# A change to a kernel

A Trainium2 kernel in raw Bass. Each change is traced through the code before it is run; then its result is given, and at the end why.

## The inputs

The reference program's inputs, by name, type and shape:

~~~text
L0_attn_u: float32 [2, 512, 256]
L0_attn_in_proj_kernel: float32 [256, 1288]
L0_attn_conv1d_weight: float32 [768, 4]
L0_attn_conv1d_bias: float32 [768]
L0_attn_dt_bias: float32 [8]
L0_attn_A_log: float32 [8]
L0_attn_D: float32 [8]
L0_attn_norm_weight: float32 [512]
L0_attn_out_proj_kernel: float32 [512, 256]
L0_ffn_in_gamma: float32 [256]
L0_ffn_in_beta: float32 [256]
L0_ffn_agg_w: float32 [256, 256]
L0_ffn_agg_b: float32 [256]
L0_ffn_pn_gamma: float32 [256]
L0_ffn_pn_beta: float32 [256]
L0_ffn_d1_w: float32 [256, 1024]
L0_ffn_d1_b: float32 [1024]
L0_ffn_d2_w: float32 [1024, 256]
L0_ffn_d2_b: float32 [256]
L0_ffn_bc_w: float32 [256, 256]
L0_ffn_bc_b: float32 [256]
L0_ffn_gate_w: float32 [256, 256]
L0_ffn_gate_b: float32 [256]
L0_ffn_out_gamma: float32 [256]
L0_ffn_out_beta: float32 [256]
~~~

## The kernel

This version passes the check below. Parts that the changes do not touch are left out, as marked.

~~~python
from contextlib import ExitStack
import concourse.bass as bass
from concourse import mybir
F32 = mybir.dt.float32
BF16 = mybir.dt.bfloat16
F32R = mybir.dt.float32r
AX = mybir.AxisListType
ALU = mybir.AluOpType
ACT = mybir.ActivationFunctionType
P = 128
def macaron_program(nc: bass.Bass, a, out):
    NB, L, D = a["u"].shape
    KT = D // P
    NT = NB * L // P
    NC = L // P
    DI, CW = a["out_proj"].shape[0], a["conv_w"].shape[1]
    NH = a["D"].shape[0]
    HD = DI // NH
    CD = a["conv_w"].shape[0]
    CT = CD // P
# ... lines 21 to 25 left out
    LAST = [NC * (b + 1) - 1 for b in range(NB)]
    ORDER = LAST + [i for i in range(NT) if i not in LAST]
    EPS_LN, EPS_FFN = 1e-5, 1e-6
    with ExitStack() as ctx:
        def sb(name, shape, dt=F32):
            return ctx.enter_context(nc.sbuf_tensor(name, shape, dt))
        def sem(name):
# ... lines 33 to 37 left out
        bank = [x[:, :] for x in banks]
# ... lines 39 to 46 left out
        S_more = sb("S_more", [P, 2, DI])
        yd = sb("yd", [P, 2, DI])
        ident = sb("ident", [P, P])
# ... lines 50 to 56 stand in the diff
        w_in = sb("w_in", [P, 2, KT, NI], F32R)
        w_out = sb("w_out", [P, XT, D])
# ... lines 59 to 63 left out
        conv_w = sb("conv_w", [P, CT, CW])
# ... lines 65 to 67 left out
        head_par = sb("head_par", [P, 3, NH])
        ROWS = [[("in_gamma", KT), ("in_beta", KT), ("agg_b", KT), ("pn_gamma", KT), ("pn_beta", KT)],
                [("d2_b", KT), ("d1_b", HT), ("norm_w", XT), ("conv_b", CT)]]
        row_at, n_rows = {}, [0, 0]
        for g, group in enumerate(ROWS):
# ... lines 73 to 120 left out
        ident_b = sb("ident_b", [P, P], BF16)
# ... lines 122 to 140 left out
        xc = sb("xc", [P, CT, NB * L])
# ... lines 142 to 149 left out
        N64 = NT * NH
        dtv = sb("dtv", [P, NT, NH])
        dtn = sb("dtn", [P, NT, NH])
        dte = sb("dte", [P, NT, NH])
        dtl = sb("dtl", [P, NT, NH])
# ... lines 155 to 177 stand in the diff
        xt = sb("xt", [P, NT, DI])
        w_rest = [xt[:, 2 * q:2 * q + 2, :].rearrange("p t n -> p (t n)") for q in range(4)]
# ... lines 180 to 186 left out
        ld_xl, ld_agg, ld_gate, ld_bc, ld_aff, ld_head, ld_in, ld_conv, ld_out = map(
            sem, "ld_xl ld_agg ld_gate ld_bc ld_aff ld_head ld_in ld_conv ld_out".split())
        ld_rows = [sem(f"ld_rows{g}") for g in range(2)]
        ld_x = [sem(f"ld_x{b}") for b in range(NB)]
        ld_d = [sem(n) for n in ("ld_d1_first", "ld_d1_second", "ld_d2_first", "ld_d2_second")]
        consts_zeroed, consts_done, gamma_ready, beta_ready, out_scaled = map(
            sem, "consts_zeroed consts_done gamma_ready beta_ready out_scaled".split())
        rows_T, cols_ready = map(sem, "rows_T cols_ready".split())
        bn_done, ag_done, ve_done, rstd_done, nb_done, nb_in_done, xn_first, xn_mamba, xn2_done, xnn_done = map(
            sem, "bn_done ag_done ve_done rstd_done nb_done nb_in_done xn_first xn_mamba xn2_done xnn_done".split())
        last_ve_done, last_rstd_done = map(sem, "last_ve_done last_rstd_done".split())
        xnT_ps, xnT_done, gate_ps, sg_done = map(sem, "xnT_ps xnT_done gate_ps sg_done".split())
        w_in_hi, w_in_lo, xnT_hi, xnT_lo = map(sem, "w_in_hi w_in_lo xnT_hi xnT_lo".split())
        xnT2_ps, xnT2_done, gate2_ps, sg2_done = map(sem, "xnT2_ps xnT2_done gate2_ps sg2_done".split())
        w_hi, w_left, w_mid, w_lo = map(sem, "w_hi w_left w_mid w_lo".split())
        centre_done, d2b_done, warm_done = map(sem, "centre_done d2b_done warm_done".split())
        xl_ps, xl_done, beta_in_done, xg_done = map(sem, "xl_ps xl_done beta_in_done xg_done".split())
        last_ps, agg_ps, c0_done, th0_done, mean0_ps, mu_done = map(
            sem, "last_ps agg_ps c0_done th0_done mean0_ps mu_done".split())
        th_done, sq_done, sq_left, sq_lo, t_left, t_lo, mean_ps, moments_done, m2_done, vs_done, rs_done, nmrs_done, c1b_done = map(
            sem, "th_done sq_done sq_left sq_lo t_left t_lo mean_ps moments_done m2_done vs_done rs_done nmrs_done c1b_done".split())
        c1_ps, gW_done, c1_done, h_ps, hs_done, hb_done, gelu_done, h_left, h_lo = map(
            sem, "c1_ps gW_done c1_done h_ps hs_done hb_done gelu_done h_left h_lo".split())
        d2_ps, rep_done, bc_ps, bc_b_done = map(sem, "d2_ps rep_done bc_ps bc_b_done".split())
        ob_done, o_done, og_done, xb_first, xb_done, x_done = map(sem, "ob_done o_done og_done xb_first xb_done x_done".split())
        dt_ps, dt_v, dt_n, dt_e, dt_l, dt_done, ea_done, dA_done, cs_ps, cs_done, rest_done, exps_done, wd_done = map(
            sem, "dt_ps dt_v dt_n dt_e dt_l dt_done ea_done dA_done cs_ps cs_done rest_done exps_done wd_done".split())
# ... lines 214 to 222 stand in the diff
            sem, "y_ps yoff_ps yo_done yd_done xo_done u_done ss_done se_done sr_done".split())
        uT_ps, uT_done, out_ps, x2_done, stored = map(
            sem, "uT_ps uT_done out_ps x2_done stored".split())
# ... lines 226 to 230 left out
        def every_partition(v):
            return as_row(v).to_broadcast([P, v.shape[0]])
# ... lines 233 to 237 left out
        TURN_WITH = {CT + 2 + i: i for i in range(NC)}
        z_bank = lambda n: 6 + n % 2
        Z_ORDER = ORDER
# ... lines 241 to 243 left out
        def offs(p):
            return sum(i % NC > 0 for i in ORDER[:p])
# ... lines 246 to 248 left out
        def _(sp):
# ... lines 250 to 263 left out
            sp.dma_start(rows_gate_b, as_row(a["gate_b"]).to_broadcast([2, D])).then_inc(ld_gate, 16)
# ... lines 265 to 270 left out
            sp.dma_start(rows_bc_b, as_row(a["bc_b"]).to_broadcast([2, D])).then_inc(ld_bc, 16)
# ... lines 272 to 279 left out
        def _(pool):
# ... lines 281 to 286 left out
            pool.affine_select(out=ident[:, :], in_=ident[:, :], compare_op=ALU.not_equal, fill=1.0, base=0,
                               pattern=[[-1, P]], channel_multiplier=1).then_inc(consts_done, 1)
            pool.affine_select(out=tri[:, :], in_=tri[:, :], compare_op=ALU.is_ge, fill=0.0, base=0,
                               pattern=[[1, P]], channel_multiplier=-1).then_inc(consts_done, 1)
            pool.affine_select(out=after[:, :], in_=after[:, :], compare_op=ALU.is_gt, fill=0.0, base=0,
                               pattern=[[-1, P]], channel_multiplier=1).then_inc(consts_done, 1)
# ... lines 293 to 301 left out
            def add_beta(x, part):
                pool.wait_ge(beta_ready, 1)
                pool.tensor_tensor(x[:, part, :], x[:, part, :],
                                   bet[:, :].unsqueeze(1).to_broadcast([P, part.stop - part.start, D]), ALU.add).then_inc(xb_done, 1)
            pool.wait_ge(consts_done, 3)
# ... lines 307 to 317 left out
            def add_xn(g):
                pair = slice(2 * g, 2 * g + 2)
                pool.wait_ge(ob_done, 2 * g + 2)
                pool.tensor_tensor(o[:, pair, :], o[:, pair, :], xn[:, pair, :], ALU.add).then_inc(o_done, 1)
# ... lines 322 to 328 left out
            ln_rstd(OUT1[2])
            ln_rstd(MAMBA[1])
# ... lines 331 to 346 stand in the diff
            def x_dt(p):
                i = ORDER[p]
# ... lines 349 to 354 left out
            def x_D(p):
                if p >= 2:
                    pool.wait_ge(yd_done, p - 1)
                per_head(xD[:, p % 2, :], xt[:, ORDER[p], :], head_par[:, 2, :]).then_inc(xD_done, 1)
            pool.wait_ge(ld_out, 16)
# ... lines 360 to 380 stand in the diff
                if ORDER[p] % NC > 0:
                    pool.wait_ge(yo_done, offs(p) + 1)
                    pool.wait_ge(xD_done, p + 1)
                    pool.tensor_tensor(xD[:, p % 2, :], xD[:, p % 2, :], yo[:, p % 2, :], ALU.add).then_inc(xo_done, 1)
                if p + 1 < NT:
                    x_dt(p + 1)
                    x_D(p + 1)
# ... lines 388 to 395 stand in the diff
                        pool.wait_ge(last_ve_done, p)
                        inv_root(last_rstd[:, p - 1:p], last_ve[:, p - 1:p], 1).then_inc(last_rstd_done, 1)
                pool.wait_ge(se_done, p + 1)
                inv_root(sr[:, ORDER[p]:ORDER[p] + 1], se[:, ORDER[p]:ORDER[p] + 1], 1).then_inc(sr_done, 1)
            def last_beta(p):
                pool.wait_ge(xn2_done, p + 1)
                add_beta(x_sb[2], slice(ORDER[p], ORDER[p] + 1))
            def add_xn2(g):
                for p in (2 * g, 2 * g + 1):
                    i = ORDER[p]
                    pool.wait_ge(ob_done, NT + p + 1)
                    pool.tensor_tensor(o[:, i, :], o[:, i, :], xn[:, i, :], ALU.add).then_inc(o_done, 1)
# ... lines 408 to 420 left out
        def _(act):
# ... lines 422 to 426 left out
            def turn(r, g):
# ... lines 428 to 430 left out
                act.activation(dst[:, :, 2 * P * g:2 * P * (g + 1)], bank[n % 2].rearrange("p (t n) -> p t n", t=KT),
                               ACT.Copy).then_inc(done, 1)
            def gate(i):
                act.wait_ge(gate_ps, i + 1)
                act.activation(sg[:, i, :], bank[(2, 3, 6, 7)[i % 4]][:, 0:D], ACT.Tanh, scale=0.5).then_inc(sg_done, 1)
# ... lines 436 to 440 left out
            def hi(q):
                act.wait_ge(ld_d[q], 16)
                if q < KT:
                    act.wait_ge(cols_ready, 1)
                    act.activation(part(q, 0), raw[q], ACT.Identity, scale=col("pn_gamma")[:, q:q + 1]).then_inc(w_hi, 1)
                else:
                    act.activation(part(q, 0), raw[q], ACT.Copy).then_inc(w_hi, 1)
            def mid(q):
                act.wait_ge(w_left, 2 * (q + 1))
                act.activation(part(q, 1), w_rest[q], ACT.Copy).then_inc(w_mid, 1)
            def in_hi(t):
                act.wait_ge(ld_in, 16)
                act.activation(w_in[:, 0, t, :], raw_in[:, t, :], ACT.Copy).then_inc(w_in_hi, 1)
            def first_pair(g):
                at = bn_before[g]
                act.wait_ge(nb_in_done, g + 1)
                for n, i in enumerate(PAIR[g]):
                    act.activation(xn[:, i, :], x_sb[0][:, i, :], ACT.Identity, bias=nb_in[:, i:i + 1], scale=rstd[:, at + n:at + n + 1])\
# ... lines 459 to 466 stand in the diff
            hi(2)
            mid(0)
# ... lines 469 to 501 left out
            def tap0(n):
                b, ct = divmod(n, CT)
                act.wait_ge(proj_ps, n + 1)
                if n >= 3:
                    act.wait_ge(xc_done, n - 2)
                act.activation(cv[:, n % 3, :], bank[(2, 3, 4)[n % 3]], ACT.Identity,
                               bias=col("conv_b")[:, ct:ct + 1], scale=conv_w[:, ct, CW - 1:CW]).then_inc(tap0_done, 1)
# ... lines 509 to 516 left out
            def silu(n):
                b, ct = divmod(n, CT)
                act.wait_ge(conv_done, (CW - 1) * (n + 1))
                act.activation(xc[:, ct, b * L:(b + 1) * L], cv[:, n % 3, :], ACT.Silu).then_inc(xc_done, 1)
            def decays():
                act.wait_ge(rest_done, 2)
# ... lines 523 to 528 left out
            def evac_x(i):
                act.wait_ge(xt_ps, i + 1)
                act.activation(xt[:, i, :], bank[i % 2], ACT.Copy).then_inc(xt_done, 1)
# ... lines 532 to 536 left out
            normalise_pair(3)
            def exp_seg(p):
                act.wait_ge(seg_ready, p + 1)
# ... lines 540 to 551 stand in the diff
            turn(1, 3)
            for n in range(1, NB * CT):
                silu(n - 1)
                if n + 1 < NB * CT and n not in (5, 8):
                    tap0(n + 1)
                if n == 4:
# ... lines 558 to 563 stand in the diff
                if n in TURN_WITH:
                    evac_x(TURN_WITH[n])
            for i in range(NC, NT):
                evac_x(i)
# ... lines 568 to 574 stand in the diff
                    act.wait_ge(out_ps, p - 1)
                act.activation(uT[:, p % 2, :, :].rearrange("p t n -> p (t n)"), bank[0], ACT.Copy).then_inc(uT_done, 1)
            def evac_xnT2(p):
                i = ORDER[p]
# ... lines 579 to 581 left out
                act.activation(xnT2[:, p % 2, :, :], bank[0][:, 0:D].rearrange("p (t n) -> p t n", t=KT), ACT.Copy)\
                   .then_inc(xnT2_done, 1)
            def gate2(p):
                act.wait_ge(gate2_ps, p + 1)
                act.activation(sg[:, ORDER[p], :], bank[1][:, 0:D], ACT.Tanh, scale=0.5).then_inc(sg2_done, 1)
            for p in range(NT):
                i = ORDER[p]
# ... lines 589 to 591 left out
                    evac_u(p - 1)
                if p in STEP_AT:
# ... lines 594 to 601 stand in the diff
                act.activation(usq, yd[:, p % 2, :], ACT.Square, accum_out=ss[:, i:i + 1]).then_inc(ss_done, 1)
                if p >= 2:
# ... lines 604 to 609 left out
        def _(pe):
            pe.wait_ge(consts_done, 3)
            pe.wait_ge(ld_xl, all_of(NB))
            pe.transpose(bank[5][:, AT_IN:AT_IN + NB * KT], xl, ident[0:NB * KT, 0:NB * KT]).then_inc(xl_ps, 1)
            def turn_rows(g):
                pe.wait_ge(ld_rows[g], all_of(len(ROWS[g])))
                pe.transpose(bank[g][:, 0:n_rows[g]], rows[g], ident[0:n_rows[g], 0:n_rows[g]]).then_inc(rows_T, 1)
            def turn(r, g):
# ... lines 618 to 620 left out
                elif n >= 2:
# ... lines 622 to 771 left out
            def project(n):
# ... lines 773 to 780 left out
                for t in range(KT):
                    for w, x in PARTS:
                        last = pe.matmul(bank[(2, 3, 4)[n % 3]], w_in[:, w, t, DI + ct * P:DI + (ct + 1) * P], xnT[:, x, t, b * L:(b + 1) * L],
                                         start=(t == 0 and w + x == 0), stop=(t == KT - 1 and w == 1))
                last.then_inc(proj_ps, 1)
            def gate_z(n):
# ... lines 787 to 790 left out
                for t in range(KT):
                    for x, w in PARTS:
                        last = pe.matmul(bank[z_bank(n)], xnT[:, x, t, i * P:(i + 1) * P], w_in[:, w, t, 0:DI],
                                         start=(t == 0 and w + x == 0), stop=(t == KT - 1 and x == 1))
                last.then_inc(z_ps, 1)
            def sums():
                pe.wait_ge(dA_done, 1)
                moving = dA[:, :, :].rearrange("p t h -> p (t h)")
                pe.matmul(bank[5][:, 0:N64], tri[:, :], moving, start=True, stop=True)
                pe.matmul(bank[5][:, N64:2 * N64], ones[:, :], moving, start=True, stop=True).then_inc(cs_ps, 1)
            def turn_x(i):
                pe.wait_ge(xc_done, CT * (i // NC + 1) - 1)
                if i >= 2:
                    pe.wait_ge(xt_done, i - 1)
                for t in range(XT):
                    last = pe.transpose(bank[i % 2][:, t * P:(t + 1) * P], xc[:, t, i * P:(i + 1) * P], ident[:, :])
                last.then_inc(xt_ps, 1)
# ... lines 808 to 814 stand in the diff
            def new_state(n):
                pe.wait_ge(xw_done, n + 1)
                pe.wait_ge(Bt_done, n + 1)
                if n >= 2:
                    pe.wait_ge(S_done, n - 1)
                else:
# ... lines 821 to 841 stand in the diff
                    turn(1, 2 + n)
                if n in DT_WITH:
                    dt_products(DT_WITH[n])
                if n == CT + 1:
                    sums()
                if n in Z_WITH:
# ... lines 848 to 853 stand in the diff
            turn_x(NC)
            new_state(2)
# ... lines 856 to 859 left out
                new_state(STATES.index(i - 1))
            def b_by_c(p):
# ... lines 862 to 871 stand in the diff
                if i % NC > 0:
                    pe.wait_ge(S_done, STATES.index(i - 1) + 1)
# ... lines 874 to 880 left out
            def within_chunk(p):
                pe.wait_ge(M_done, p + 1)
# ... lines 883 to 887 left out
                for h in range(NH):
                    last = pe.matmul(bank[6][:, h * HD:(h + 1) * HD], M[:, p % 2, h, :], xdt[:, p % 2, h * HD:(h + 1) * HD],
                                     start=True, stop=True)
                last.then_inc(y_ps, 1)
            def turn_u(p):
# ... lines 893 to 895 left out
                elif p == 1:
                    pe.wait_ge(uT_done, 1)
                for t in range(XT):
                    last = pe.transpose(bank[0][:, t * P:(t + 1) * P], yd[:, p % 2, t * P:(t + 1) * P], ident[:, :])
# ... lines 900 to 910 left out
            def turn_xn2(p):
                i = ORDER[p]
                pe.wait_ge(xn2_done, p + 1)
                pe.wait_ge(uT_done, min(p + 2, NT))
                for t in range(KT):
                    last = pe.transpose(bank[0][:, t * P:(t + 1) * P], xn[:, i, t * P:(t + 1) * P], ident[:, :])
                last.then_inc(xnT2_ps, 1)
# ... lines 918 to 924 stand in the diff
                    pe.matmul(bank[1][:, 0:D], xnT2[:, p % 2, t, :], w_gate[:, t, :], start=(t == 0), stop=False)
                pe.matmul(bank[1][:, 0:D], ones_r[:, :], gate_b_parts[:, :], start=False, stop=True).then_inc(gate2_ps, 1)
# ... lines 927 to 960 left out
        def _(dve):
            def ln_stats(k, src, wait):
# ... lines 963 to 971 left out
                dve.tensor_scalar(ve[:, at:bn_before[k + 1]], mv[:, at:bn_before[k + 1], 1], LN_EPS[k], None, ALU.add).then_inc(ve_done, 1)
# ... lines 973 to 976 left out
            def without_high(q, at, to):
                dve.wait_ge(w_hi, q + 1)
                if q < KT:
                    dve.scalar_tensor_tensor(out=w_rest[q][:, at:to], in0=raw[q][:, at:to], scalar=col("pn_gamma")[:, q:q + 1],
                                             in1=part(q, 0)[:, at:to], op0=ALU.mult, op1=ALU.subtract).then_inc(w_left, (to - at) // 512)
                else:
                    dve.tensor_tensor(w_rest[q][:, at:to], raw[q][:, at:to], part(q, 0)[:, at:to], ALU.subtract).then_inc(w_left, (to - at) // 512)
            def low(q, at, to):
                dve.wait_ge(w_mid, q + 1)
                dve.tensor_tensor(part(q, 2)[:, at:to], w_rest[q][:, at:to], part(q, 1)[:, at:to], ALU.subtract).then_inc(w_lo, (to - at) // 512)
# ... lines 987 to 992 left out
            def centring():
                dve.wait_ge(consts_done, 3)
                dve.tensor_copy(ident_b[:, :], ident[:, :]).then_inc(centre_done, 1)
                dve.tensor_tensor(centre[:, 0, :], ident[:, :], avg[:, :], ALU.subtract).then_inc(centre_done, 1)
                dve.tensor_scalar(centre[:, 1, :], avg[:, :], -1.0, None, ALU.mult).then_inc(centre_done, 1)
                dve.tensor_copy(centre[:, 2, :], avg[:, :]).then_inc(centre_done, 1)
            def last_columns():
# ... lines 1000 to 1003 left out
                dve.tensor_tensor(xc_col[:, :, :], xcol[:, :, :], over_t(bank[5][:, AT_MEAN:AT_MEAN + NB]), ALU.subtract).then_inc(xl_done, 1)
# ... lines 1005 to 1008 left out
                dve.tensor_copy(xg[:, :, NB:NB + 1], col("in_beta").unsqueeze(2)).then_inc(beta_in_done, 1)
                dve.wait_ge(xl_ps, 3)
                dve.tensor_scalar(vs[:, :], bank[5][:, AT_VAR:AT_VAR + NB], 1.0 + EPS_FFN, EPS_LN * EPS_FFN, ALU.mult, ALU.add).then_inc(vs_done, 1)
            def d2_bias():
                dve.tensor_copy(d2b[:, :, 0, :], wide(col("d2_b"))).then_inc(d2b_done, 1)
                dve.wait_ge(d2b_done, 1)
                dve.tensor_tensor(d2b[:, :, 1, :], d2b[:, :, 0, :], d2b_high[:, :, 0, :], ALU.subtract).then_inc(d2b_done, 1)
                dve.wait_ge(d2b_done, 2)
                dve.tensor_tensor(d2b[:, :, 2, :], d2b[:, :, 1, :], d2b_high[:, :, 1, :], ALU.subtract).then_inc(d2b_done, 1)
            def first_thought():
                dve.wait_ge(agg_ps, 1)
                dve.tensor_tensor(c0[:, :], agg_out[:, :, NB], col("agg_b"), ALU.add).then_inc(c0_done, 1)
                dve.wait_ge(c0_done, 1)
                dve.wait_ge(rs_done, 1)
                for b in range(NB):
                    dve.scalar_tensor_tensor(out=th[:, 0, :, b], in0=agg_out[:, :, b], scalar=rs[:, b:b + 1], in1=c0[:, :], op0=ALU.mult,
                                             op1=ALU.add).then_inc(th0_done, 1)
            def hidden_bias():
                dve.wait_ge(c1_ps, 2)
                dve.tensor_tensor(c1_half[:, :], bank[6][:, 0:HT], col("d1_b"), ALU.add).then_inc(c1_done, 1)
                dve.wait_ge(c1_done, 1)
                dve.tensor_tensor(c1[:, :], bank[6][:, HT:2 * HT], c1_half[:, :], ALU.add).then_inc(c1_done, 1)
            def second_thought():
                dve.wait_ge(agg_ps, 2)
                dve.tensor_tensor(th[:, 1, :, :], agg_out[:, :, 0:NB], wide(c0[:, :]), ALU.add).then_inc(th0_done, 1)
            def thought_centred(f):
                dve.wait_ge(mean0_ps, f + 1)
                mean = bank[5][:, AT_MEAN:AT_MEAN + NB]
                dve.tensor_tensor(T[:, :, 0, :], th[:, f, :, :], over_t(mean), ALU.subtract).then_inc(th_done, 1)
# ... lines 1038 to 1040 left out
            def step_parts(f, s):
# ... lines 1042 to 1044 left out
                dve.tensor_tensor(T[:, :, 1, :], now, T_high[:, :, 0, :], ALU.subtract).then_inc(t_left, 1)
                dve.tensor_tensor(T[:, :, 4, :], now, now, ALU.mult).then_inc(sq_done, 1)
                dve.wait_ge(t_left, n + 1)
                dve.tensor_tensor(T[:, :, 2, :], T[:, :, 1, :], T_high[:, :, 1, :], ALU.subtract).then_inc(t_lo, 1)
                dve.wait_ge(sq_done, n + 1)
                dve.tensor_tensor(T[:, :, 5, :], T[:, :, 4, :], T_high[:, :, 4, :], ALU.subtract).then_inc(sq_left, 1)
                dve.wait_ge(sq_left, n + 1)
                dve.tensor_tensor(T[:, :, 6, :], T[:, :, 5, :], T_high[:, :, 5, :], ALU.subtract).then_inc(sq_lo, 1)
            def step_mean(f, s):
# ... lines 1054 to 1056 left out
                dve.tensor_reduce(moments[:, :, :], sums.rearrange("p k (c b) -> p k b c", c=3), AX.X, ALU.add).then_inc(moments_done, 1)
# ... lines 1058 to 1141 left out
            def gate_bias():
# ... lines 1143 to 1147 left out
                dve.scalar_tensor_tensor(out=gate_b_parts[0:2, :], in0=gate_b_parts[0:2, :].bitcast(F32), scalar=after[0:2, 0:1],
                                         in1=rows_gate_b, op0=ALU.mult, op1=ALU.add).then_inc(gate_b_done, 1)
            def broadcast_bias():
# ... lines 1151 to 1155 left out
                dve.scalar_tensor_tensor(out=bc_b_parts[0:2, :], in0=bc_b_parts[0:2, :].bitcast(F32), scalar=after[0:2, 0:1],
                                         in1=bc_b_low, op0=ALU.mult, op1=ALU.add).then_inc(bc_b_done, 1)
# ... lines 1158 to 1262 left out
            def second_part(g):
                cols_g = slice(2 * P * g, 2 * P * (g + 1))
                dve.wait_ge(xnT_hi, g + 1)
                dve.tensor_tensor(xnT[:, 1, :, cols_g], bank[g % 2].rearrange("p (t n) -> p t n", t=KT),
                                  xnT[:, 0, :, cols_g].bitcast(F32), ALU.subtract).then_inc(xnT_lo, 1)
            second_part(0)
            second_part(1)
            by_tile = lambda v: v.unsqueeze(1).to_broadcast([P, NT, NH])
            flat = lambda v: v[:, :, :].rearrange("p t h -> p (t h)")
            def dt_start():
                dve.wait_ge(ld_head, all_of(3))
                dve.wait_ge(dt_ps, NT)
                sums = bank[5][:, 0:2 * N64].rearrange("p (t c h) -> p t c h", t=NT, c=2)
                dve.tensor_tensor(dtv[:, :, :], sums[:, :, 0, :], by_tile(head_par[:, 0, :]), ALU.add).then_inc(dt_v, 1)
                dve.wait_ge(dt_v, 1)
                dve.tensor_tensor(dtv[:, :, :], dtv[:, :, :], sums[:, :, 1, :], ALU.add).then_inc(dt_v, 1)
                dve.wait_ge(dt_v, 2)
                dve.scalar_tensor_tensor(out=flat(dtn), in0=flat(dtv), scalar=-1.0, in1=flat(dtv), op0=ALU.mult, op1=ALU.min).then_inc(dt_n, 1)
            def dt_end():
                dve.wait_ge(dt_l, 1)
                dve.scalar_tensor_tensor(out=flat(dt), in0=flat(dtv), scalar=0.0, in1=flat(dtl), op0=ALU.max, op1=ALU.add).then_inc(dt_done, 1)
                dve.wait_ge(dt_done, 1)
# ... lines 1285 to 1294 stand in the diff
                dve.wait_ge(tap0_done, n + 1)
                for k in range(1, CW):
# ... lines 1297 to 1299 left out
                    dve.scalar_tensor_tensor(out=dst, in0=bank[(2, 3, 4)[n % 3]][:, 0:L - k], scalar=conv_w[:, ct, CW - 1 - k:CW - k],
                                             in1=dst, op0=ALU.mult, op1=ALU.add).then_inc(conv_done, 1)
# ... lines 1302 to 1311 stand in the diff
                    dve.wait_ge(st_ps, n - 1)
                dve.tensor_copy(Bt[:, n % 2, :], bank[5][:, 0:P]).then_inc(Bt_done, 1)
            def advance(n):
                i = STATES[n]
                if i % NC > 0:
                    dve.wait_ge(S_done, n)
                    dve.tensor_tensor(heads(Sd[:, n % 2, :]), heads(state(i - 1)), dec[:, i, :].unsqueeze(2).to_broadcast([P, NH, HD]),
                                      ALU.mult).then_inc(Sd_done, 1)
                dve.wait_ge(st_ps, n + 1)
                if i % NC == 0:
                    dve.tensor_copy(state(i), bank[6 + n % 2]).then_inc(S_done, 1)
# ... lines 1323 to 1328 stand in the diff
                    second_part(2 + n)
                if n == 4:
# ... lines 1331 to 1333 left out
                if n == CT + 1:
                    sums()
# ... lines 1336 to 1341 stand in the diff
                if n == CT + 4:
                    advance(0)
                    evac_B(2)
                    advance(1)
            evac_B(3)
            for n in range(2, len(STATES)):
# ... lines 1348 to 1364 stand in the diff
                dve.wait_ge(out_ps, p + 1)
                dve.wait_ge(sr_done, p + 1)
                dve.scalar_tensor_tensor(out=x_sb[2][:, i, :], in0=bank[7][:, 0:D], scalar=sr[:, i:i + 1],
                                         in1=x_sb[1][:, i, :], op0=ALU.mult, op1=ALU.add).then_inc(x2_done, 1)
                ln_stats(IN2[p], tiles_of(x_sb[2]), lambda i: dve.wait_ge(x2_done, p + 1))
                if i in LAST:
                    dve.tensor_scalar(last_ve[:, p:p + 1], mv[:, bn_before[IN2[p]], 1:2], 1.0 + EPS_FFN, EPS_LN * EPS_FFN, ALU.mult, ALU.add)\
                       .then_inc(last_ve_done, 1)
            def next_xn(p):
                i, k = ORDER[p], IN2[p]
# ... lines 1375 to 1377 left out
                if i in LAST:
                    dve.wait_ge(last_rstd_done, p + 1)
                    dve.tensor_scalar(xnn[:, p, :], x_sb[2][:, i, :], mv[:, at, 0:1], last_rstd[:, p:p + 1], ALU.subtract, ALU.mult)\
                       .then_inc(xnn_done, 1)
            def gated_2(g):
                for p in (2 * g, 2 * g + 1):
                    dve.wait_ge(sg2_done, p + 1)
# ... lines 1385 to 1391 stand in the diff
                step = STEP_AT.get(p)
                if step == 0:
# ... lines 1394 to 1401 stand in the diff
                    next_xn(p - 2)
                if i % NC > 0:
# ... lines 1404 to 1406 left out
                    elif offs(p) >= 2:
                        dve.wait_ge(xo_done, offs(p) - 1)
                    dve.tensor_tensor(heads(yo[:, j, :]), heads(bank[7]), ecs[:, i, :].unsqueeze(2).to_broadcast([P, NH, HD]), ALU.mult)\
# ... lines 1410 to 1424 left out
                dve.tensor_tensor(yd[:, j, :], bank[6], xD[:, j, :], ALU.add).then_inc(yd_done, 1)
# ... lines 1426 to 1439 left out
                dve.tensor_scalar(se[:, i:i + 1], ss[:, i:i + 1], 1.0 / DI, EPS_LN, ALU.mult, ALU.add).then_inc(se_done, 1)
# ... lines 1441 to 1489 left out
~~~

## The check

Each version is built for the chip and then run in the instruction-level simulator with its race detector on. The run must end, and the outputs must be finite and agree with the reference within bounds. A version can fail by a data race, a semaphore race, a deadlock, NaN or inf, wrong values, a read of memory that it has not written, or a refusal by the build. The simulator fills memory that was never written with NaN and refuses most reads of bytes that still belong to an earlier tile.

## Change 1, to the kernel above

~~~diff
--- before.py
+++ after.py
@@ -50,7 +50,12 @@
         ones = sb("ones", [P, P])
         avg = sb("avg", [P, P])
         tri = sb("tri", [P, P])
-        after_r = sb("after_r", [P, P], F32R)
+        below = sb("below", [P, P], BF16)
+        quarter = sb("quarter", [P, 9])
+        q_all, q_plus, q_high, q_hi = [quarter[:, n:n + 1] for n in range(5, 9)]
+        head_of_row = sb("head_of_row", [P, NH])
+        tile_of_row = sb("tile_of_row", [P, 4])
+        row_tiles = sb("row_tiles", [P, 16])
         ones_r = sb("ones_r", [P, P], F32R)
         mhalf = sb("mhalf", [P, 1])
         NI = a["in_proj"].shape[1]
@@ -155,23 +160,25 @@
         dt = sb("dt", [P, NT, NH])
         ea = sb("ea", [P, NH])
         dA = sb("dA", [P, NT, NH])
-        dA_parts = sb("dA_parts", [P, 2, NT, NH], F32R)
         cs = sb("cs", [P, NT, NH])
         tot = dte
         ecs = sb("ecs", [P, NT, NH])
         dec = sb("dec", [P, NT, NH])
         rest, erest = dtn, dtl
         wd = sb("wd", [P, NT, NH])
-        R = sb("R", [P, 2, NH, P], F32R)
-        R_lo = w_in[:, :, :, :].rearrange("p c t n -> p (c t n)")[:, 0:2 * NH * P].rearrange("p (j h l) -> p j h l", j=2, h=NH)
+        QT = NT // 2
+        cs_hi = sb("cs_hi", [P, 2, P], F32R)
+        cs_rows = sb("cs_rows", [P, 2, P])
+        seg_mov = sb("seg_mov", [P, 2, NH, P], F32R)
+        seg_stat = w_in[:, :, :, :].rearrange("p c t n -> p (c t n)")[:, 0:NT * P].rearrange("p (i l) -> p i l", i=NT)
         E_yo = sb("E_yo", [P, 2 * NH * P + 2 * DI])
         E = E_yo[:, 0:2 * NH * P].rearrange("p (j h l) -> p j h l", j=2, h=NH)
         yo = E_yo[:, 2 * NH * P:].rearrange("p (j n) -> p j n", j=2)
         raw_in = E_yo[:, 0:KT * NI].rearrange("p (t n) -> p t n", t=KT)
         M = E
-        GT = sb("GT", [P, 2, P])
+        after = sb("after", [P, P])
         Bt = sb("Bt", [P, 2, P])
-        after = GT[:, 0, :]
+        cs4 = Bt
         rows_gate_b = Bt[0:2, :, :].rearrange("o a p -> o (a p)")
         rows_bc_b = yd[0:2, 1, 0:D]
         bc_b_low = yd[0:2, 1, D:2 * D]
@@ -214,9 +221,10 @@
         proj_ps, tap0_done, conv_done, xc_done, z_ps, sz_done = map(
             sem, "proj_ps tap0_done conv_done xc_done z_ps sz_done".split())
         ones_r_done, gate_b_done, rows_zeroed = map(sem, "ones_r_done gate_b_done rows_zeroed".split())
-        after_done, dA_hi, dA_lo, R_lo_first, R_lo_done = map(sem, "after_done dA_hi dA_lo R_lo_first R_lo_done".split())
-        R_done, seg_ready, E_done, M_done, G_ps, GT_done, Bt_ps, Bt_done = map(
-            sem, "R_done seg_ready E_done M_done G_ps GT_done Bt_ps Bt_done".split())
+        row_of, csT_ps, cs_hi_done, cs_rows_done, mov_done, stat_done = map(
+            sem, "row_of csT_ps cs_hi_done cs_rows_done mov_done stat_done".split())
+        seg_ready, E_done, M_done, G_ps, Bt_ps, Bt_done = map(
+            sem, "seg_ready E_done M_done G_ps Bt_ps Bt_done".split())
         xt_ps, xt_done, xdt_done, xw_done, xD_done, st_ps, Sd_done, S_done = map(
             sem, "xt_ps xt_done xdt_done xw_done xD_done st_ps Sd_done S_done".split())
         y_ps, yoff_ps, yo_done, yd_done, xo_done, u_done, ss_done, se_done, sr_done = map(
@@ -331,16 +339,17 @@
             ln_rstd(OUT1[3])
             ln_rstd(MAMBA[2])
             ln_rstd(MAMBA[3])
-            def seg_moving(p):
-                if p >= 2:
-                    pool.wait_ge(seg_ready, p - 1)
-                pool.tensor_tensor(R[:, p % 2, :, :], dA_parts[:, 0, ORDER[p], :].bitcast(F32).unsqueeze(2).to_broadcast([P, NH, P]),
-                                   tri[:, :].unsqueeze(1).to_broadcast([P, NH, P]), ALU.mult).then_inc(R_done, 1)
-            def seg_moving_lo(p):
+            def seg_moving(g):
+                pool.wait_ge(row_of, 8)
+                pool.wait_ge(cs_rows_done, 5)
+                pool.tensor_tensor(seg_mov[:, g, :, :], cs_rows[:, g, :].unsqueeze(1).to_broadcast([P, NH, P]),
+                                   head_of_row[:, :].unsqueeze(2).to_broadcast([P, NH, P]), ALU.mult).then_inc(mov_done, 1)
+            def seg_stationary():
                 pool.wait_ge(z_ps, NT)
-                pool.wait_ge(dA_lo, 1)
-                pool.tensor_tensor(R_lo[:, p, :, :], dA_parts[:, 1, ORDER[p], :].bitcast(F32).unsqueeze(2).to_broadcast([P, NH, P]),
-                                   tri[:, :].unsqueeze(1).to_broadcast([P, NH, P]), ALU.mult).then_inc(R_lo_first, 1)
+                pool.wait_ge(proj_ps, NB * CT)
+                for g in range(2):
+                    pool.tensor_tensor(seg_stat[:, QT * g:QT * (g + 1), :], cs_hi[:, g, :].bitcast(F32).unsqueeze(1).to_broadcast([P, QT, P]),
+                                       tile_of_row[:, :].unsqueeze(2).to_broadcast([P, QT, P]), ALU.mult).then_inc(stat_done, 1)
             def per_head(dst, src, w):
                 return pool.tensor_tensor(dst.rearrange("p (h q) -> p h q", h=NH), src.rearrange("p (h q) -> p h q", h=NH),
                                           w.unsqueeze(2).to_broadcast([P, NH, HD]), ALU.mult)
@@ -360,21 +369,18 @@
             pool.wait_ge(cols_ready, 2)
             for t in range(XT):
                 pool.tensor_scalar(w_out[:, t, :], w_out[:, t, :], col("norm_w")[:, t:t + 1], None, ALU.mult).then_inc(out_scaled, 1)
-            pool.wait_ge(dA_hi, 1)
             seg_moving(0)
-            seg_moving(1)
             pool.wait_ge(wd_done, 1)
             for n, i in enumerate(STATES):
                 pool.wait_ge(xt_done, i + 1)
                 if n >= 2:
                     pool.wait_ge(st_ps, n - 1)
                 per_head(xw[:, n % 2, :], xt[:, i, :], wd[:, i, :]).then_inc(xw_done, 1)
-                if n == 1:
-                    seg_moving_lo(0)
-            seg_moving_lo(1)
+                if n == 3:
+                    seg_moving(1)
+                    seg_stationary()
             x_dt(0)
             x_D(0)
-            seg_moving(2)
             for p in range(NT):
                 if p in STEP_AT:
                     thought_rstd(STEPS + STEP_AT[p])
@@ -388,8 +394,6 @@
                 if p >= 3:
                     pool.wait_ge(xn2_done, p - 2)
                     add_beta(x_sb[2], slice(ORDER[p - 3], ORDER[p - 3] + 1))
-                if p + 3 < NT:
-                    seg_moving(p + 3)
                 if p >= 1:
                     ln_rstd(IN2[p - 1])
                     if ORDER[p - 1] in LAST:
@@ -459,8 +463,6 @@
                        .then_inc(xn_first, 1)
             act.wait_ge(consts_zeroed, 6)
             act.activation(warm[:, :], mhalf[:, :], ACT.Gelu).then_inc(warm_done, 1)
-            act.wait_ge(consts_done, 3)
-            act.activation(after_r[:, :], after[:, :], ACT.Copy).then_inc(after_done, 1)
             act.activation(ones_r[:, :], ones[:, :], ACT.Copy).then_inc(ones_r_done, 1)
             hi(0)
             hi(1)
@@ -540,12 +542,9 @@
                 if p >= 2:
                     act.wait_ge(y_ps, p - 1)
                 act.activation(E[:, p % 2, :, :].rearrange("p h l -> p (h l)"), seg_ps[:, :], ACT.Exp).then_inc(E_done, 1)
-            def seg_moving_lo(p):
-                act.wait_ge(seg_ready, p - 1)
-                for h in range(NH):
-                    last = act.activation(R_lo[:, p % 2, h, :], tri[:, :], ACT.Identity,
-                                          scale=dA_parts[:, 1, ORDER[p], h:h + 1].bitcast(F32))
-                last.then_inc(R_lo_done, 1)
+            def split_sums():
+                act.wait_ge(csT_ps, 1)
+                act.activation(cs_hi[:, :, :], bank[5][:, 2 * N64:2 * N64 + 2 * P].rearrange("p (g l) -> p g l", g=2), ACT.Copy).then_inc(cs_hi_done, 1)
             tap0(0)
             turn(1, 2)
             tap0(1)
@@ -558,6 +557,7 @@
                     softplus()
                 if n == 7:
                     decays()
+                    split_sums()
                     tap0(9)
                 if n in Z_WITH:
                     silu_z(Z_WITH[n])
@@ -568,7 +568,6 @@
                 if i == NC + 1:
                     silu(NB * CT - 1)
             exp_seg(0)
-            seg_moving_lo(2)
             def evac_u(p):
                 act.wait_ge(uT_ps, p + 1)
                 if p >= 2:
@@ -594,8 +593,6 @@
                     gelu(STEPS + STEP_AT[p])
                 if p >= 2:
                     evac_xnT2(p - 2)
-                if p + 3 < NT:
-                    seg_moving_lo(p + 3)
                 act.wait_ge(u_done, p + 1)
                 if p >= 1:
                     act.wait_ge(ss_done, p)
@@ -808,7 +805,8 @@
                 if i in STATES:
                     n = STATES.index(i)
                     if n == 0:
-                        pe.wait_ge(rest_done, 2)
+                        pe.wait_ge(cs_hi_done, 1)
+                        pe.wait_ge(cs_rows_done, 1)
                     else:
                         pe.wait_ge(Bt_done, n)
                     pe.transpose(bank[5][:, 0:P], xc[:, XT, i * P:(i + 1) * P], ident[:, :]).then_inc(Bt_ps, 1)
@@ -821,21 +819,26 @@
                     pe.wait_ge(sz_done, NT - 1 + n)
                 pe.matmul(bank[6 + n % 2], Bt[:, n % 2, :], xw[:, n % 2, :], start=True, stop=True).then_inc(st_ps, 1)
             def segments(p):
-                pe.wait_ge(R_done, p + 1)
+                i = ORDER[p]
+                g = i // QT
+                pe.wait_ge(mov_done, g + 1)
+                pe.wait_ge(stat_done, g + 1)
                 if p >= 1:
                     pe.wait_ge(E_done, p)
                 else:
                     pe.wait_ge(conv_done, (CW - 1) * (NB * CT - 1))
-                if p < 2:
-                    pe.wait_ge(R_lo_first, p + 1)
-                else:
-                    pe.wait_ge(R_lo_done, p - 1)
-                pe.wait_ge(after_done, 1)
+                    pe.wait_ge(row_of, 4)
                 for j in range(2):
-                    for part_of_dA, moving in enumerate((R[:, p % 2, :, :], R_lo[:, p % 2, :, :])):
-                        last = pe.matmul(bank[2 + j], after_r[:, :], moving.rearrange("p h l -> p (h l)")[:, j * 512:(j + 1) * 512],
-                                         start=(part_of_dA == 0), stop=(part_of_dA == 1))
+                    pe.matmul(bank[2 + j], seg_stat[:, i, :], seg_mov[:, g, 4 * j:4 * (j + 1), :], start=True, stop=False)
+                for j in range(2):
+                    last = pe.matmul(bank[2 + j], ident_b[:, :], below[:, :].unsqueeze(1).to_broadcast([P, 4, P]), start=False, stop=True)
                 last.then_inc(seg_ready, 1)
+            def turn_sums():
+                pe.wait_ge(rest_done, 2)
+                pe.wait_ge(cs_done, 2)
+                for g in range(2):
+                    last = pe.transpose(bank[5][:, 2 * N64 + g * P:2 * N64 + (g + 1) * P], cs4[:, g, :], ident[:, :])
+                last.then_inc(csT_ps, 1)
             for n in range(NB * CT):
                 project(n)
                 if n < 2:
@@ -848,6 +851,8 @@
                     gate_z(Z_WITH[n])
                 if n == NB * CT - 1:
                     new_state(0)
+                if n == CT + 2:
+                    turn_sums()
                 if n in TURN_WITH:
                     turn_x(TURN_WITH[n])
             new_state(1)
@@ -862,10 +867,10 @@
                 tok = slice(ORDER[p] * P, (ORDER[p] + 1) * P)
                 if p == 0:
                     pe.wait_ge(xt_done, NT)
-                elif p >= 4:
-                    pe.wait_ge(sg2_done, p - 3)
                 else:
-                    pe.wait_ge(GT_done, p)
+                    pe.wait_ge(M_done, p)
+                    if p >= 4:
+                        pe.wait_ge(sg2_done, p - 3)
                 pe.matmul(bank[1][:, 0:P], xc[:, XT, tok], xc[:, XT + 1, tok], start=True, stop=True).then_inc(G_ps, 1)
             def from_state(p):
                 i = ORDER[p]
@@ -918,7 +923,7 @@
             def gate2(p):
                 pe.wait_ge(xnT2_done, p + 1)
                 if p + 3 < NT:
-                    pe.wait_ge(GT_done, p + 4)
+                    pe.wait_ge(M_done, p + 4)
                 else:
                     pe.wait_ge(sg2_done, p)
                 for t in range(KT):
@@ -1285,10 +1290,6 @@
                 dve.wait_ge(ea_done, 1)
                 dve.scalar_tensor_tensor(out=dA[:, :, :], in0=dt[:, :, :], scalar=-1.0, in1=by_tile(ea[:, :]), op0=ALU.mult,
                                          op1=ALU.mult).then_inc(dA_done, 1)
-                dve.wait_ge(dA_done, 1)
-                dve.tensor_copy(dA_parts[:, 0, :, :].rearrange("p t h -> p (t h)"), flat(dA)).then_inc(dA_hi, 1)
-                dve.wait_ge(dA_hi, 1)
-                dve.tensor_tensor(dA_parts[:, 1, :, :], dA[:, :, :], dA_parts[:, 0, :, :].bitcast(F32), ALU.subtract).then_inc(dA_lo, 1)
             heads = lambda v: v.rearrange("p (h q) -> p h q", h=NH)
             def convolve(n):
                 b, ct = divmod(n, CT)
@@ -1302,10 +1303,36 @@
             def sums():
                 dve.wait_ge(cs_ps, 1)
                 dve.tensor_copy(flat(cs), bank[5][:, 0:N64]).then_inc(cs_done, 1)
+                dve.tensor_copy(cs4[:, :, :].rearrange("p g (r n) -> p g r n", r=4),
+                                bank[5][:, 0:N64].rearrange("p (g n) -> p g n", g=2).unsqueeze(2).to_broadcast([P, 2, 4, N64 // 2])).then_inc(cs_done, 1)
                 dve.tensor_copy(flat(tot), bank[5][:, N64:2 * N64]).then_inc(rest_done, 1)
                 dve.wait_ge(cs_done, 1)
                 dve.wait_ge(rest_done, 1)
                 dve.tensor_tensor(flat(rest), flat(tot), flat(cs), ALU.subtract).then_inc(rest_done, 1)
+            def row_constants():
+                dve.tensor_reduce(head_of_row[:, :], ident[:, :].rearrange("p (j h) -> p h j", h=NH), AX.X, ALU.add).then_inc(row_of, 1)
+                dve.tensor_reduce(row_tiles[:, :], ident[:, :].rearrange("p (j h) -> p j h", h=NH), AX.X, ALU.add).then_inc(row_of, 1)
+                dve.wait_ge(row_of, 2)
+                dve.tensor_reduce(tile_of_row[:, :], row_tiles[:, :].rearrange("p (r t) -> p t r", t=QT), AX.X, ALU.add).then_inc(row_of, 1)
+                dve.tensor_scalar(below[:, :], tri[:, :], -1.0, 1e30, ALU.add, ALU.mult).then_inc(row_of, 1)
+                dve.tensor_reduce(quarter[:, 0:4], ident[:, :].rearrange("p (q n) -> p q n", q=4), AX.X, ALU.add).then_inc(row_of, 1)
+                dve.wait_ge(row_of, 5)
+                dve.tensor_reduce(quarter[:, 6:8], quarter[:, 0:4].rearrange("p (q n) -> p q n", q=2), AX.X, ALU.add).then_inc(row_of, 1)
+                dve.tensor_tensor(quarter[:, 4:6], quarter[:, 0:2], quarter[:, 2:4], ALU.subtract).then_inc(row_of, 1)
+                dve.wait_ge(row_of, 7)
+                dve.tensor_tensor(q_hi, quarter[:, 4:5], q_all, ALU.subtract).then_inc(row_of, 1)
+            def sum_rows():
+                dve.wait_ge(cs_hi_done, 1)
+                dve.wait_ge(row_of, 8)
+                dve.tensor_scalar(cs_rows[:, :, :], bank[5][:, 2 * N64:2 * N64 + 2 * P].rearrange("p (g l) -> p g l", g=2), q_all, None, ALU.mult)\
+                   .then_inc(cs_rows_done, 1)
+                dve.wait_ge(cs_rows_done, 1)
+                dve.scalar_tensor_tensor(out=cs_rows[:, :, :], in0=cs_hi[:, :, :].bitcast(F32), scalar=q_hi, in1=cs_rows[:, :, :], op0=ALU.mult,
+                                         op1=ALU.add).then_inc(cs_rows_done, 2)
+                dve.wait_ge(cs_rows_done, 3)
+                dve.tensor_scalar(cs_hi[:, :, :], cs_rows[:, :, :], q_high, q_plus, ALU.mult, ALU.add).then_inc(cs_rows_done, 1)
+                dve.wait_ge(cs_rows_done, 4)
+                dve.tensor_scalar(cs_rows[:, :, :], cs_rows[:, :, :], q_plus, q_high, ALU.mult, ALU.add).then_inc(cs_rows_done, 1)
             def evac_B(n):
                 dve.wait_ge(Bt_ps, n + 1)
                 if n >= 2:
@@ -1323,6 +1350,7 @@
                 else:
                     dve.wait_ge(Sd_done, n - i // NC)
                     dve.tensor_tensor(state(i), Sd[:, n % 2, :], bank[6 + n % 2], ALU.add).then_inc(S_done, 1)
+            row_constants()
             for n in range(NB * CT):
                 convolve(n)
                 if n < 2:
@@ -1336,6 +1364,7 @@
                 if n == CT + 2:
                     dve.wait_ge(exps_done, 2)
                     dve.tensor_tensor(flat(wd), flat(erest), flat(dt), ALU.mult).then_inc(wd_done, 1)
+                    sum_rows()
                     evac_B(0)
                 if n == CT + 3:
                     evac_B(1)
@@ -1348,17 +1377,10 @@
                 advance(n)
                 if n + 2 < len(STATES):
                     evac_B(n + 2)
-            def masked(p):
-                dve.wait_ge(G_ps, p + 1)
-                if p >= 2:
-                    dve.wait_ge(M_done, p - 1)
-                if p == 0:
-                    dve.wait_ge(after_done, 1)
-                dve.tensor_tensor(GT[:, p % 2, :], bank[1][:, 0:P], tri[:, :], ALU.mult).then_inc(GT_done, 1)
             def weights(p):
                 dve.wait_ge(E_done, p + 1)
-                dve.wait_ge(GT_done, p + 1)
-                dve.tensor_tensor(M[:, p % 2, :, :], E[:, p % 2, :, :], GT[:, p % 2, :].unsqueeze(1).to_broadcast([P, NH, P]), ALU.mult)\
+                dve.wait_ge(G_ps, p + 1)
+                dve.tensor_tensor(M[:, p % 2, :, :], E[:, p % 2, :, :], bank[1][:, 0:P].unsqueeze(1).to_broadcast([P, NH, P]), ALU.mult)\
                    .then_inc(M_done, 1)
             def residual(p):
                 i = ORDER[p]
@@ -1385,7 +1407,6 @@
                     gated(ORDER[p])
             def out_stats_2(g):
                 ln_stats(OUT2 + g, tiles_of(o), lambda i: dve.wait_ge(o_done, PAIRS + ORDER.index(i) + 1))
-            masked(0)
             weights(0)
             for p in range(NT):
                 i, j = ORDER[p], p % 2
@@ -1394,8 +1415,6 @@
                     thought_centred(1)
                 if step is not None:
                     step_parts(1, step)
-                if p + 1 < NT:
-                    masked(p + 1)
                 if step is not None:
                     step_mean(1, step)
                 if p >= 2 and p - 1 != NB:
~~~

### Trace

1. The diff hunk by hunk.
- Tables: `after_r` goes; `below` (BF16), `quarter`, `head_of_row` [P,NH], `tile_of_row` [P,4], `row_tiles` [P,16] come in.
- Buffers: `dA_parts`, `R`, `R_lo`, `GT` go; `cs_hi`, `cs_rows`, `seg_mov` come in; `seg_stat` overlays `w_in`; `after` gets its own tensor; `cs4 = Bt`.
- Semaphores: `row_of, csT_ps, cs_hi_done, cs_rows_done, mov_done, stat_done` replace the `dA`, `R`, `GT` and `after_done` ones.
- Pool: `seg_moving(g)` and `seg_stationary()`, called around the `STATES` loop.
- Act: the `after_r` copy and `seg_moving_lo` go; `split_sums()` comes in at n == 7.
- PE: new `segments`, `turn_sums` at n == CT + 2, and new waits before the B transpose, `b_by_c` and `gate2`.
- DVE: the `dA` split and `masked` go; `row_constants`, `sum_rows` and the copy to `cs4` come in; `weights` reads bank 1 directly.

2. Sizes. `seg_mov[:, g, 4 * j:4 * (j + 1), :]` for j in 0, 1 covers heads 0 to 7 and fills a 512-column bank per half, so NH = 8. `cs4` is `Bt`, [P, 2, 128], rearranged with r=4 into rows of `N64 // 2`; so N64 = 64, NT = 8, QT = 4. This matches `tile_of_row` having 4 columns.

3. Is the split algebra right, supposing the masks hold? Row k = r*32 + t*8 + h of the transposed sums holds cs for tile t, head h. `quarter[:, 0:4]` are row-quarter indicators q0..q3. `quarter[:, 4:6]` = (q0−q2, q1−q3), so `q_all` (column 5) = q1−q3. `quarter[:, 6:8]` = (q0+q1, q2+q3), that is `q_plus`, `q_high`. `q_hi` = q0−q2−q1+q3. After the first two `sum_rows` instructions the quarters of `cs_rows` hold hi, cs−hi, −hi, −cs+hi. Then `cs_hi` becomes 1, 1, −hi, −lo and `cs_rows` becomes hi, lo, 1, 1. The product sums to cs[l] − cs[s], which is the wanted exponent. The arithmetic closes provided the head and tile masks are right.

4. The masks, each from `ident`.
- `head_of_row`: `ident[:, :].rearrange("p (j h) -> p h j", h=NH)` is a [128, 8, 16] view; reducing X leaves [128, 8], one column per head, and the output is [128, 8]. Right.
- `quarter[:, 0:4]`: [128, 4, 32] reduced to [128, 4]. Right.
- `tile_of_row`: `row_tiles[:, :].rearrange("p (r t) -> p t r", t=QT)` is [128, 4, 4] reduced to [128, 4]. It needs all 16 columns of `row_tiles`, with column index row//8.
- `row_tiles`: `dve.tensor_reduce(row_tiles[:, :], ident[:, :].rearrange("p (j h) -> p h j", h=NH), AX.X, ALU.add)`. Does the input yield 16 columns? The view is again [128, 8, 16], because the result keeps h and sums over j. The reduction produces 8 values per partition, while the output names 16. A view with j kept would produce 16; this one does not.

5. Does anything make the 8-into-16 reduction legal? There is no slice on the output, and `row_tiles = sb("row_tiles", [P, 16])` is a fixed shape. NH cannot be 16, by step 2. The Trainium skill (DVE scalar operands and state) states that the writes to the destination are counted exactly, and a program writing fewer elements than the destination pattern promises hangs. So the instruction is malformed for the engine. The input's kept dimensions, (128, 8), and the output's shape, (128, 16), disagree at the call itself, where the builder sees both. The builder's own test is not printed, so this is inference: a shape check there refuses it.

6. If no check stopped it, what would follow? Either a stall on the count, or columns 8 to 15 of `row_tiles` stay unwritten and the next reduce, with r = 2 and 3, reads columns 8 to 15. Even the 8 written columns would mark row%8, not row//8, so `tile_of_row` would be wrong. No branch gives a right result, since `seg_stat` is multiplied by `tile_of_row`.

7. Remaining places, briefly. `row_of` is raised only on DVE, a FIFO engine: 1 head, 2 row_tiles, 3 tile, 4 `below`, 5 quarter, 6, 7, 8. The PE wait `row_of` 4 covers `below`; Pool's wait of 8 covers the masks. That closes by count.

8. `cs_rows_done`: +1, +2, +1, +1 reaches 5. The waits 1, 3, 4 on DVE and 5 on Pool fit. PE's wait of 1 before the B transpose covers DVE's read of bank 5, and `cs_hi_done` covers Act's read. `seg_stationary` runs behind `seg_moving(1)` on Pool, and so behind 5, and reads the final `cs_hi`.

9. `seg_stat` overlay: `NT * P` = 1024 floats of `w_in[:, 0, 0, :]`, columns for z and x. `pool.wait_ge(z_ps, NT)` and `pool.wait_ge(proj_ps, NB * CT)` order it after both matmul families printed as readers.

10. `cs4` is `Bt`: DVE fills it after `cs_ps`; `evac_B(0)` overwrites it after `Bt_ps`, which PE raises behind `turn_sums` on its own in-order queue. `rows_gate_b` also lies in `Bt`, and `gate_bias` reads it on DVE; its call is left out.

11. Cycle at n = 7, 8: Act's `split_sums` waits for `csT_ps`, which PE raises after `project(8)` and any gate. `tap0(8)` precedes `split_sums` on Act, and DVE's `sums()` at n = 7 needs only `cs_ps`. `Z_WITH` is left out, so whether a `gate_z` at PE n = 8 needs a later `silu_z` cannot be told here.

12. Bank 1: `weights(p)` reads it after `G_ps`; `b_by_c(p)` waits `M_done` p and `gate2` waits `M_done` p + 4, so the removed `GT_done` waits are replaced. `below` gives 0 or −1e30, and exp of that sum is finite. The bf16 pair and the F32R pair each match within their own matmul.

13. Weighing. The shape disagreement in `row_tiles` is certain on every schedule and is met when the instruction is built, before anything runs. The forecast is a refusal by the build; if the builder let it through, unwritten columns or a count stall would come next.

Verdict before the run: the build refuses it (chance of passing: 4 in 100).

### Result

The version passed the check. It also gave the right result on a Trainium2 chip.

## Why change 1 passed

A near version failed with a data race:

~~~text
RaceCondition: Serialization hazard (Pool instruction with Q7 core 4 reading SBUF partitions 64-79 then Pool instruction with Q7 core 0 reading SBUF partitions 64-79): the earlier instruction is Pool instruction #42 and engine Pool is only synchronized with Pool instructions through #38 when the current instruction issues; two Q7 cores both reading, or both writing, the same 16 SBUF partitions at the same time can corrupt data and hang the Pool engine (seen on trn2 hardware). Make the Pool engine wait for the earlier instruction's completion before it issues the current one.
Earlier instruction:
[cut]
~~~

From that version to this one:

~~~diff
--- before.py
+++ after.py
@@ -341,9 +341,8 @@
             ln_rstd(MAMBA[3])
             def seg_moving(g):
-                pool.wait_ge(row_of, 4)
-                pool.wait_ge(cs_rows_done, 4)
-                pool.tensor_tensor(seg_mov[0:64, g, :, :], cs_rows[0:64, g, :].unsqueeze(1).to_broadcast([64, NH, P]),
-                                   head_of_row[0:64, :].unsqueeze(2).to_broadcast([64, NH, P]), ALU.mult).then_inc(mov_done, 1)
-                pool.tensor_copy(seg_mov[64:P, g, :, :], head_of_row[64:P, :].unsqueeze(2).to_broadcast([64, NH, P])).then_inc(mov_done, 1)
+                pool.wait_ge(row_of, 8)
+                pool.wait_ge(cs_rows_done, 5)
+                pool.tensor_tensor(seg_mov[:, g, :, :], cs_rows[:, g, :].unsqueeze(1).to_broadcast([P, NH, P]),
+                                   head_of_row[:, :].unsqueeze(2).to_broadcast([P, NH, P]), ALU.mult).then_inc(mov_done, 1)
             def seg_stationary():
                 pool.wait_ge(z_ps, NT)
@@ -823,5 +822,5 @@
                 i = ORDER[p]
                 g = i // QT
-                pe.wait_ge(mov_done, 2 * (g + 1))
+                pe.wait_ge(mov_done, g + 1)
                 pe.wait_ge(stat_done, g + 1)
                 if p >= 1:
@@ -1333,4 +1332,6 @@
                 dve.wait_ge(cs_rows_done, 3)
                 dve.tensor_scalar(cs_hi[:, :, :], cs_rows[:, :, :], q_high, q_plus, ALU.mult, ALU.add).then_inc(cs_rows_done, 1)
+                dve.wait_ge(cs_rows_done, 4)
+                dve.tensor_scalar(cs_rows[:, :, :], cs_rows[:, :, :], q_plus, q_high, ALU.mult, ALU.add).then_inc(cs_rows_done, 1)
             def evac_B(n):
                 dve.wait_ge(Bt_ps, n + 1)
~~~

The easiest place to break is Pool's `seg_moving`. The settled rule is that a Pool compute instruction counts its Q7 cores from the operand's start partition. The message adds that two cores must not read the same 16 partitions at once.

The near version split the work at partition 64. Its `pool.tensor_copy(seg_mov[64:P, g, :, :], ...)` makes core 0 read partitions 64-79. A full-height Pool instruction reads those with core 4. The message shows that pair, with Pool synchronised only through #38 and the earlier instruction at #42. Instruction #42 is likely one of the `w_out` scalings just before `seg_moving(0)`, since the near `tensor_tensor` on `0:64` does not reach partition 64.

Here one `tensor_tensor` over `seg_mov[:, g, :, :]` starts at partition 0, so each core keeps its own 16 partitions. The ones the copy supplied now come from DVE's `cs_rows[:, :, :], q_plus, q_high`, which leaves hi, lo, 1, 1.

The counts follow. `cs_rows_done` reaches 1+2+1+1 = 5, which Pool awaits; `row_of` reaches 8; `mov_done` rises once per call, matching `g + 1`.

The masks are sound too: `"p (j h) -> p j h"` gives `row_tiles` 16 columns, row//8, and `tile_of_row` sums them over r.

The trace in hindsight. Step 4 went wrong by misquoting the deciding line. The code reads `dve.tensor_reduce(row_tiles[:, :], ident[:, :].rearrange("p (j h) -> p j h", h=NH)`, not `-> p h j`, which belongs to the `head_of_row` line above it. The view is [128, 16, 8]; reducing h leaves 16 values for the 16 columns. Step 4 even said that a view with j kept would produce 16.

Steps 5, 6 and 13 rest on that misreading and fall with it: no shape disagrees, no count is short, and columns 8 to 15 are written. The disagreement was never a fault of this version.

No step visited the start partitions of the Pool operands. The printed `seg_moving` and `seg_stationary` use all partitions from 0, which would have closed the hazard. Steps 3, 7 and 8 hold on recount.

To carry over. When a reduce over a rearranged view decides the forecast, copy its pattern string again from the code before counting columns. When Pool work is split or merged by partitions, compare the start partition of each Pool operand with those of unsynchronised Pool neighbours.
